# A change to a kernel

A Trainium2 kernel in raw Bass. Each change is traced through the code before it is run; then its result is given, and at the end why.

## The inputs

From the reference program:

~~~python
kernel_name = 'mk_xattn_ffn_d2_seqx_r4_8a31a8'
~~~

The reference program's inputs, by name, type and shape:

~~~text
x: float32 [16, 256, 256]
ctx_768: float32 [16, 256, 192]
mask_BxS_bk0: bool [16, 256]
L0_xattn_q_w: float32 [256, 256]
L0_xattn_q_b: float32 [256]
L0_xattn_kv_w: float32 [192, 512]
L0_xattn_kv_b: float32 [512]
L0_xattn_proj_w: float32 [256, 256]
L0_xattn_proj_b: float32 [256]
L0_ffn_w_gate: float32 [704, 256]
L0_ffn_w_up: float32 [704, 256]
L0_ffn_w_down: float32 [256, 704]
L1_xattn_Wq: float32 [256, 256]
L1_xattn_Wkv: float32 [512, 192]
L1_ffn_ternary_weight: int32 [256, 256]
L1_ffn_bias: float32 [256]
L1_ffn_act_scale: float32 []
~~~

## The kernel

This version passes the check below. Parts that the changes do not touch are left out, as marked.

~~~python
from contextlib import ExitStack
import concourse.bass as bass
from concourse import mybir
F32 = mybir.dt.float32
F16 = mybir.dt.float16
I32 = mybir.dt.int32
U8 = mybir.dt.uint8
ALU = mybir.AluOpType
ACT = mybir.ActivationFunctionType
AX_X = mybir.AxisListType.X
P = 128
B, N, C = 16, 256, 256
CC = 192
H, D = 16, 16
I = 704
BLK = 16
T = N // P
KC = C // P
CK = CC // 2
IC = 6
IP = IC * P
GC = I // 2
HB = 32
ROWS = 4 * D
MROW = 96
MSC = 64.0
SCALE = float(D) ** -0.5
EPS = 1e-5
WS = 64.0
HS = 16.0
# ... lines 31 to 39 stand in the diff
    amax, scale, inv, t1, sh, scaled, sh16, sl16 = [c[:, 0:n] for c in sc]
    wide = lambda a: a.rearrange("p (b k) -> p b k", k=BLK)
    rep = lambda a: a.unsqueeze(2).to_broadcast([P, n, BLK])
    vec = nc.vector
    s_amax = step(vec.tensor_reduce(amax, wide(src), AX_X, ALU.max, apply_absolute_value=True))
    need(s_amax)
    s_scale = step(vec.tensor_scalar(scale, amax, 1.0 / 6.0, 1e-12, ALU.mult, ALU.max))
    need(s_scale)
    s_inv = step(vec.reciprocal(inv, scale))
    s_scaled = step(vec.tensor_scalar(scaled, scale, gain, None, ALU.mult))
    need(s_inv)
    s_xn = step(vec.tensor_tensor(wide(f0), wide(src), rep(inv), ALU.mult))
    need(s_scaled)
    s_t1 = step(vec.scalar_tensor_tensor(t1, scaled, 2.0 ** 15 + 1, scaled, ALU.mult, ALU.subtract))
# ... lines 54 to 70 left out
def two_layers(nc, x, ctx_768, mask, q_w, q_b, kv_w, kv_b, proj_w, proj_b, w_gate, w_up, w_down,
# ... lines 72 to 75 left out
    with ExitStack() as ctx:
        sems = {}
        def sem(name):
            if name not in sems:
                sems[name] = ctx.enter_context(nc.semaphore(name))
            return sems[name]
        def sb(name, shape, dt=F32, stack=ctx):
            return stack.enter_context(nc.sbuf_tensor(name, shape, dt))
        banks = ctx.enter_context(nc.psum_tensor("banks", [P, 8, 512], F32))
        bank = lambda n: banks[:, n, :]
        ident = sb("ident", [P, P])
        ident16 = sb("ident16", [P, P], F16)
        w_q0 = sb("w_q0", [P, 2, KC, C], F16)
        w_q1 = sb("w_q1", [P, 2, KC, C], F16)
        w_pj = sb("w_pj", [P, 2, KC, C], F16)
        w_kv0 = sb("w_kv0", [CK + 1, 2, 2, 2 * C], F16)
        w_kv1 = sb("w_kv1", [CK, 2, 2, 2 * C], F16)
        w_gu = sb("w_gu", [P, 2, KC, 2 * I], F16)
        w_dn = sb("w_dn", [P, 2, IC, C], F16)
        w_t = sb("w_t", [P, KC, C], F16)
        qb = sb("qb", [P, 2])
        pb = sb("pb", [P, C])
        b1 = sb("b1", [P, C])
# ... lines 99 to 104 stand in the diff
        v1_next = sb("v1_next", [P, T, C])
        xb = sb("xb", [P, T, C])
        x1 = sb("x1", [P, T, C])
        x2 = sb("x2", [P, T, C])
        oT = sb("oT", [P, 4, N])
# ... lines 110 to 113 left out
        PER = {"x_loaded": 16, "c_loaded": 16, "m_loaded": 16, "scores_ready": 32, "max_taken": 32,
               "sT_filled": 32, "probs_ready": 32, "pv_done": 8, "o_bank_read": 4,
               "hq_ready": 2, "hid_ready": 4, "o0_rsum": 2, "o1_rsum": 2, "x3_ready": 2, "out_stored": 16, "dve_chain": 40}
        for n in range(SHARED):
            PER[f"misc_filled{n}"] = PER[f"misc_read{n}"] = len(MISC) // SHARED
        for l in (0, 1):
            PER[f"q_stored{l}"] = PER[f"k_stored{l}"] = 16
            PER[f"q_stack{l}"] = PER[f"k_stack{l}"] = 64
            PER[f"m_stack{l}"] = 32
        for s in "PFQL":
            PER[f"{s}_stats"] = PER[f"{s}_mv"] = PER[f"{s}_y"] = 2
# ... lines 125 to 131 stand in the diff
            nat_pj = sb("nat_pj", [P, KC, C], F32, own)
            nat_q1 = sb("nat_q1", [P, KC, C], F32, own)
            nat_kv0 = sb("nat_kv0", [CK + 1, 2, 2 * C], F32, own)
            nat_kv1 = sb("nat_kv1", [P, 4, CC], F32, own)
            nat_gu = [sb(f"nat_gu{n}", [P, IC, C], F32, own) for n in (0, 1)]
# ... lines 137 to 139 left out
            g0 = sb("setup_f0", [P, IC * C], F32, own)
            g1 = sb("setup_f1", [P, IC * C], F32, own)
            g16 = sb("setup_r", [P, IC * C], F16, own)
            parts = sb("setup_parts", [P, 2, IC * C], F16, own)
# ... lines 144 to 147 left out
            def _(sp):
# ... lines 149 to 151 left out
                for name, dst, src in (
                    ("gu0", nat_gu[0][:, 0:IC - 1, :], w_gate[0:whole, :].rearrange("(c p) n -> p c n", p=P)),
                    ("gu0", nat_gu[0][0:I - whole, IC - 1, :], w_gate[whole:I, :]),
                    ("gu1", nat_gu[1][:, 0:IC - 1, :], w_up[0:whole, :].rearrange("(c p) n -> p c n", p=P)),
                    ("gu1", nat_gu[1][0:I - whole, IC - 1, :], w_up[whole:I, :]),
# ... lines 157 to 160 left out
                    ("kv0", nat_kv0[0:CK, :, :], kv_w.rearrange("(c p) n -> p c n", p=CK)),
                    ("kv0", nat_kv0[CK:CK + 1, 0, :], kv_b.unsqueeze(0)),
# ... lines 163 to 165 left out
                    ("vec", b1[:, :], bias1.partition_broadcast(P)),
                    ("vec", asc[:, :], act_scale.partition_broadcast(P)),
                ):
# ... lines 169 to 174 stand in the diff
                             ).then_inc(sem("k_dram_zeroed"), 16)
                sp.wait_ge(sem("k_dram_zeroed"), 16)
                sp.wait_ge(sem("nat_vec"), 64)
            @block.gpsimd
            def _(pool):
                nc.gpsimd.memset(nat_gu[0][:, IC - 1, :], 0.0).then_inc(sem("nat_zeroed"), 1)
                nc.gpsimd.memset(nat_gu[1][:, IC - 1, :], 0.0).then_inc(sem("nat_zeroed"), 1)
# ... lines 182 to 210 left out
            def _(dve):
# ... lines 212 to 220 left out
                def split(w, nat):
                    link(nc.vector.tensor_copy(w[:, 0, :, :], nat))
                    nc.vector.tensor_tensor(w[:, 1, :, :], nat, w[:, 0, :, :], ALU.subtract)
# ... lines 224 to 244 left out
                for n in range(3):
# ... lines 246 to 248 left out
                    fp4_quantize(nc, step, need, src, IC * C // BLK, qsc, g0[:, :], g1[:, :], g16[:, :],
                                 parts[:, 0, :], parts[:, 1, :], WS).then_inc(sem("parts_ready"), 1)
# ... lines 251 to 262 left out
            def _(pe):
                pe.wait_ge(sem("ident_ready"), 2)
                pe.wait_ge(sem("nat_q1"), 16)
                for c in range(KC):
                    for o in range(KC):
                        last = nc.tensor.transpose(bank(0)[:, c * C + o * P:c * C + (o + 1) * P],
                                                   nat_q1[:, o, c * P:(c + 1) * P], ident[:, :])
                last.then_inc(sem("tr32_ready"), 1)
                pe.wait_ge(sem("nat_kv1"), 16)
                for c in range(2):
                    for o in range(4):
                        last = nc.tensor.transpose(banks[0:CK, 1 + c, o * P:(o + 1) * P],
                                                   nat_kv1[:, o, c * CK:(c + 1) * CK], ident[:, :])
                    last.then_inc(sem("tr32_ready"), 1)
                pe.wait_ge(sem("nat_tf_ready"), 1)
                for c in range(KC):
                    for o in range(KC):
                        last = nc.tensor.transpose(bank(3)[:, c * C + o * P:c * C + (o + 1) * P],
                                                   nat_tf[:, o, c * P:(c + 1) * P], ident[:, :])
                last.then_inc(sem("tr32_ready"), 1)
                for n in range(3):
                    pe.wait_ge(sem("parts_ready"), n + 1)
                    for p in range(2):
                        for k in range(2):
                            t16 = bank(4 + (n * 4 + p * 2 + k) % 4).bitcast(F16)
                            for c in range(IC):
                                at = (c * KC + k) * P if n < 2 else (k * IC + c) * P
# ... lines 290 to 297 stand in the diff
        p_yT = sb("p_yT", [P, 2, KC, N], F16)
        q_parts = [sb(f"q_parts{l}", [P, 2, 2, N], F16) for l in (0, 1)]
        k_parts = [sb(f"k_parts{l}", [P, 2, 2, N], F16) for l in (0, 1)]
        negmax = [sb(f"negmax{l}", [P, T, H]) for l in (0, 1)]
        m_parts = [sb(f"m_parts{l}", [P, T, 2, H], F16) for l in (0, 1)]
        m_T = [sb(f"m_T{l}", [2 * H, N], F16) for l in (0, 1)]
        probs = sb("probs", [P, 8, T * N])
        rsum = sb("rsum", [P, T, H])
        o_n = sb("o_n", [P, T, C])
        o_nT = sb("o_nT", [P, 2, KC, N], F16)
        f_y = sb("f_y", [P, T, C])
# ... lines 309 to 315 stand in the diff
        hqT = sb("hqT", [P, 2, IC, N], F16)
        q_y = sb("q_y", [P, T, C])
        q_yT = sb("q_yT", [P, 2, KC, N], F16)
# ... lines 319 to 322 left out
        l_xT = sb("l_xT", [P, KC, N], F16)
# ... lines 324 to 330 left out
        def ready(eng, name, i, k=None):
            per = PER[name]
            eng.wait_ge(sem(name), i * per + (per if k is None else k))
            if eng is nc.sync:
                settle(eng)
        def before(eng, name, i):
            eng.wait_ge(sem(name), i * PER[name])
            if eng is nc.sync:
                settle(eng)
        def settle(eng):
            eng.sem_inc(sem("settled"), 1)
        def bank_of(name):
            return 5 + MISC.index(name) % SHARED
# ... lines 344 to 346 left out
        def filled(ins, name):
            ins.then_inc(sem(f"misc_filled{MISC.index(name) % SHARED}"), 1)
        def wait_filled(eng, name, i):
            at = MISC.index(name)
            ready(eng, f"misc_filled{at % SHARED}", i, at // SHARED + 1)
        def read(ins, name):
            ins.then_inc(sem(f"misc_read{MISC.index(name) % SHARED}"), 1)
        def wait_read(eng, name, i):
            at = MISC.index(name)
            ready(eng, f"misc_read{at % SHARED}", i, at // SHARED + 1)
        O_BANK = 4
        block = ctx.enter_context(nc.Block())
        @block.sync
        def _(sp):
            def store_parts(which, l):
                parts, dram = (q_parts, q_dram) if which == "q" else (k_parts, k_dram)
                sp.dma_start(dram[l].rearrange("c (m h) d t -> (h d) c m t", m=2),
                             parts[l][:, :, :, :]).then_inc(sem(f"{which}_stored{l}"), 16)
            def fill_stack(which, l):
                dram, dst = (q_dram, 0) if which == "q" else (k_dram, 1)
                for s in range(4):
                    c = s // 2 if which == "q" else s % 2
                    sp.dma_start(stacks[l][dst][s * D:(s + 1) * D, :, :],
                                 dram[l][c].rearrange("h d t -> d h t")).then_inc(sem(f"{which}_stack{l}"), 16)
            def load_max(l):
                for c in range(2):
# ... lines 373 to 385 stand in the diff
                before(sp, "m_f_ready", i)
                before(sp, "Q_rstd_m", i)
                with nc.allow_non_contiguous_dma(reason="256 bytes"):
                    sp.dma_start(m_in[:, :], mask[((i + B - 3) & (B - 1)), :].rearrange("(t p) -> p t", p=P)
                                 ).then_inc(sem("m_loaded"), 16)
                ready(sp, "k_stack1", i)
                ready(sp, "k_part_lo1", i)
                store_parts("k", 1)
                ready(sp, "k_part_lo0", i)
                before(sp, "k_stack0", i)
                store_parts("k", 0)
                ready(sp, "k_stored0", i)
                ready(sp, "pv_done", i, 4)
                fill_stack("k", 0)
                ready(sp, "q_part_lo0", i)
                before(sp, "q_stack0", i)
                store_parts("q", 0)
                ready(sp, "q_stored0", i)
                fill_stack("q", 0)
# ... lines 405 to 419 stand in the diff
                sp.wait_ge(sem(f"q_stored{l}"), 16 * (PASSES + 1))
        @block.tensor
        def _(pe):
            def transpose32(name, src, rows, i):
                wait_free(pe, name, i)
                for c in range(2):
                    for t in range(T):
                        last = nc.tensor.transpose(
                            banks[0:rows, bank_of(name), c * N + t * P:c * N + (t + 1) * P],
                            src[:, t, c * rows:(c + 1) * rows], ident[:, :])
                filled(last, name)
            def transpose16(name, srcs, rows, i):
                wait_free(pe, name, i)
                t16 = bank(bank_of(name)).bitcast(F16)
                for n, s in enumerate(srcs):
                    last = nc.tensor.transpose(t16[0:rows, n * P:(n + 1) * P], s, ident16[:, :])
                filled(last, name)
            def product(dst, a, b, chunks):
                terms = [(p_a, p_b, c) for c in chunks for p_a, p_b in ((0, 0), (1, 0), (0, 1))]
                for n, (p_a, p_b, c) in enumerate(terms):
                    last = nc.tensor.matmul(dst, a(p_a, c), b(p_b, c), start=(n == 0), stop=(n == len(terms) - 1))
                return last
            def features(name, w, xT, rows, i):
                wait_free(pe, name, i)
                for m in range(2):
                    last = product(bank(bank_of(name))[:, m * N:(m + 1) * N],
                                   lambda p, c: w[0:rows[c], p, c, m * P:(m + 1) * P],
                                   lambda p, c: xT[0:rows[c], p, c, :], range(2))
                filled(last, name)
            def tokens(name, xT, w, rows, at, i):
                wait_free(pe, name, i)
                for t in range(T):
                    last = product(bank(bank_of(name))[:, t * C:(t + 1) * C],
                                   lambda p, c: xT[0:rows[c], p, c, t * P:(t + 1) * P],
                                   lambda p, c: w[0:rows[c], p, c, at:at + C], range(len(rows)))
# ... lines 455 to 465 stand in the diff
            def scores_t(l, g, i):
                for h in range(4 * g, 4 * g + 4):
                    ready(pe, "probs_ready", i, l * H + h - 1)
                    for c in range(T):
                        last = nc.tensor.matmul(bank(2 + h % 2)[:, c * N:(c + 1) * N],
                                                stacks[l][1][0:MROW + 2, h, c * P:(c + 1) * P],
                                                stacks[l][0][0:MROW + 2, h, :], start=True, stop=True)
                    last.then_inc(sem("sT_filled"), 1)
            def values(l, g, i):
                ready(pe, "probs_ready", i, l * H + 4 * g + 4)
                if g % 2 == 0:
                    ready(pe, "o_bank_read", i, 2 * l + g // 2)
                for c in range(T):
                    for j in range(4):
                        h = 4 * g + j
                        last = nc.tensor.matmul(bank(O_BANK)[j * HB:(j + 1) * HB, (g % 2) * N:(g % 2 + 1) * N],
                                                v_aug[l][:, c, h, :], probs[:, h % 8, c * N:(c + 1) * N],
                                                start=(c == 0), stop=(c == T - 1), skip_group_check=True)
                last.then_inc(sem("pv_done"), 1)
            def o_rows(name, t, i):
                wait_free(pe, name, i)
                for g in range(4):
                    last = nc.tensor.transpose(bank(bank_of(name))[:, g * P:(g + 1) * P],
                                               oT[:, g, t * P:(t + 1) * P], ident[:, :])
                filled(last, name)
            def hidden_t(t, i):
                for p in range(2):
                    transpose16(f"HT{t}" + "hl"[p], [hq[:, t, p, c * P:(c + 1) * P] for c in range(IC)], P, i)
            def gate_up(t, c, i):
                for name, off in ((f"G{t}{c}", 0), (f"U{t}{c}", I)):
                    wait_free(pe, name, i)
                    last = product(bank(bank_of(name))[:, 0:GC],
                                   lambda p, k: f_qT[:, p, k, t * P:(t + 1) * P],
                                   lambda p, k: w_gu[:, p, k, off + c * GC:off + (c + 1) * GC], range(KC))
                    filled(last, name)
            def max_t(name, l, i):
                ready(pe, f"m_parts_ready{l}", i)
# ... lines 503 to 534 stand in the diff
                wait_free(pe, "LF", i)
                for t in range(T):
                    for c in range(KC):
                        last = nc.tensor.matmul(bank(bank_of("LF"))[:, t * C:(t + 1) * C],
# ... lines 539 to 591 stand in the diff
            def exp(l, g, i):
                for h in range(4 * g, 4 * g + 4):
                    at = l * H + h
                    ready(act, "sT_filled", i, at + 1)
                    if h % 4 == 0:
                        ready(act, "pv_done", i, l * 4 + g - 1)
                    nc.scalar.activation(probs[:, h % 8, :], bank(2 + h % 2), ACT.Exp, scale=SCALE
                                         ).then_inc(sem("probs_ready"), 1)
            def copy_o(l, half, i):
                wait_filled(act, "OT1" if l else "RO1", i)
                ready(act, "pv_done", i, 4 * l + 2 * half + 2)
                nc.scalar.activation(oT[:, 2 * half:2 * half + 2, :],
                                     bank(O_BANK).rearrange("p (g n) -> p g n", g=2), ACT.Copy
                                     ).then_inc(sem("o_bank_read"), 1)
            def halves(name, rows=P):
                return banks[0:rows, bank_of(name), :].rearrange("p (c n) -> p c n", c=2)
            def hi_and_full(name, hi, rows, i):
                wait_filled(act, name, i)
                nc.scalar.activation(hi, halves(name, rows), ACT.Copy)
                read(nc.scalar.activation(full[name][0:rows, :, :], halves(name, rows), ACT.Copy), name)
            def copy16(name, dst, src, i):
                wait_filled(act, name, i)
                read(nc.scalar.activation(dst, src(bank(bank_of(name)).bitcast(F16)), ACT.Copy), name)
            def hidden_T(t, i):
                for p in range(2):
                    copy16(f"HT{t}" + "hl"[p], hqT[:, p, :, t * P:(t + 1) * P],
                           lambda b: b[:, 0:IP].rearrange("p (c n) -> p c n", c=IC), i)
            def silu_of(t, c, i):
                ready(act, "hid_ready", i, 2 * t + c - 1)
                wait_filled(act, f"G{t}{c}", i)
# ... lines 622 to 646 stand in the diff
                    for m in range(2):
# ... lines 648 to 674 stand in the diff
                copy_o(1, 1, i)
        @block.gpsimd
        def _(pool):
            def norm(s, dst, i, factor=None):
                x_ = {"P": x_in, "F": x1, "Q": x2, "L": x3}[s]
                ready(pool, f"{s}_mv", i)
                settle(pool)
                nc.gpsimd.tensor_scalar(var_eps[s][:, :], mean_var[s][:, :, 1], EPS, None, ALU.add
                                        ).then_inc(sem(f"{s}_ve"), 1)
                nc.gpsimd.tensor_scalar(neg_mean[s][:, :], mean_var[s][:, :, 0], -1.0, None, ALU.mult
# ... lines 685 to 697 left out
                for t in range(T):
                    nc.gpsimd.tensor_scalar(dst[:, t, :], x_[:, t, :], neg_mean[s][:, t:t + 1], r[:, t:t + 1],
                                            ALU.add, ALU.mult).then_inc(sem(f"{s}_y"), 1)
            def lo_of(name, lo, hi, rows, ready_name, i):
                wait_read(pool, name, i)
                nc.gpsimd.tensor_tensor(lo, full[name][0:rows, :, :], hi, ALU.subtract
                                        ).then_inc(sem(ready_name), 1)
            with pool.Fori(1, PASSES + 1) as i:
                before(pool, "pv_done", i)
                settle(pool)
                nc.gpsimd.tensor_copy(v_aug[1][:, :, :, 0:D],
# ... lines 709 to 737 stand in the diff
            def statistics(s, src, i):
                for t in range(T):
                    nc.vector.bn_stats(stats[s][:, t, :], src[:, t, :]).then_inc(sem(f"{s}_stats"), 1)
                for t in range(T):
                    ready(dve, f"{s}_stats", i, t + 1)
                    settle(dve)
# ... lines 744 to 765 stand in the diff
                nc.vector.reciprocal(rsum[:, t, :], o[:, :, D]).then_inc(sem(f"o{l}_rsum"), 1)
                ready(dve, f"o{l}_rsum", i, t + 1)
                read(nc.vector.tensor_tensor(o_n[:, t, :].rearrange("p (h d) -> p h d", h=H), o[:, :, 0:D],
                                             rsum[:, t, :].unsqueeze(2).to_broadcast([P, H, D]), ALU.mult), name)
            def hidden(t, c, i):
                wait_read(dve, f"G{t}{c}", i)
                wait_filled(dve, f"U{t}{c}", i)
                ins = nc.vector.scalar_tensor_tensor(hid[:, t, c * GC:(c + 1) * GC],
                                                     bank(bank_of(f"U{t}{c}"))[:, 0:GC], 1.0 / WS,
                                                     silu[:, c, :], ALU.mult, ALU.mult)
                read(ins, f"U{t}{c}")
                wait_read(dve, f"U{t}{c}", i)
                dve.sem_inc(sem("hid_ready"), 1)
            with dve.Fori(1, PASSES + 1) as i:
# ... lines 780 to 785 left out
                def quantize_hidden(t):
                    fp4_quantize(nc, step, need, hid[:, t, :], I // BLK, qsc, f0[:, :], f1[:, :], r16[:, :],
# ... lines 788 to 847 stand in the diff
        "L1_xattn_Wkv", "L1_ffn_ternary_weight", "L1_ffn_bias", "L1_ffn_act_scale"]
def kernel(**inputs):
# ... lines 850 to 867 left out
~~~

## The check

Each version is built for the chip and then run in the instruction-level simulator with its race detector on. The run must end, and the outputs must be finite and agree with the reference within bounds. A version can fail by a data race, a semaphore race, a deadlock, NaN or inf, wrong values, a read of memory that it has not written, or a refusal by the build. The simulator fills memory that was never written with NaN and refuses most reads of bytes that still belong to an earlier tile.

## Change 1, to the kernel above

~~~diff
--- before.py
+++ after.py
@@ -31,9 +31,10 @@
 LAG = 3
 PASSES = B + LAG
 MAGIC = 1.5 * 2.0 ** 23
-MISC = """RO0 RO1 K1 V1 CT PX PK PV PQ HT0h HT0l XI LF OT0 OT1 OX HT1h HT1l DN PJ QX Q1 PM FT
-          G00 U00 G01 U01 QM G10 U10 G11 U11""".split()
+MISC = """K1 V1 CT PX RO0 RO1 PK PQ HT0h HT0l PV OT0 OT1 HT1h HT1l OX DN XI LF PJ QX Q1 FT
+          G00 U00 G01 U01 G10 U10 G11 U11 QM PM""".split()
 SHARED = 3
+MAXIMA = [(0, n) for n in range(8)] + [(1, n) for n in range(16)] + [(0, n) for n in range(8, 16)]
 assert len(MISC) % SHARED == 0
 def fp4_quantize(nc, step, need, src, blocks, sc, f0, f1, r16, hi, lo, gain):
     n = blocks
@@ -99,6 +100,8 @@
         asc = sb("asc", [P, 1])
         asc_inv = sb("asc_inv", [P, 1])
         minus_half = sb("minus_half", [P, T])
+        x_in = sb("x_in", [P, T, C])
+        c_in = sb("c_in", [P, T, CC])
         ctxT = sb("ctxT", [CK + 1, 2, 2, N], F16)
         stacks = [[sb(f"{a}_stack{l}", [P, H, N], F16) for a in "qk"] for l in (0, 1)]
         v_aug = [sb(f"v_aug{l}", [P, T, H, HB]) for l in (0, 1)]
@@ -125,7 +128,7 @@
             PER[f"{s}_nm"] = PER[f"{s}_ve"] = PER[f"{s}_rstd"] = 1
         once = ("ctxT_lo k_part_lo1 p_yT_lo k_part_lo0 q_part_lo0 o_nT_lo f_q_ready l_x_ready m_f_ready "
                 "m_part_hi0 m_part_hi1 m_parts_ready0 m_parts_ready1 v_aug1_ready x3b_ready xb_ready "
-                "Q_rstd_m L_rstd_m q_yT_hi q_part_hi1")
+                "Q_rstd_m L_rstd_m q_yT_lo q_part_lo1")
         PER.update((name, 1) for name in once.split())
         with ExitStack() as own:
             nat_q0 = sb("nat_q0", [P, KC, C], F32, own)
@@ -169,6 +172,10 @@
                     sp.dma_start(dst, src).then_inc(sem("nat_" + name), 16)
                 with nc.allow_non_contiguous_dma(reason="256 biases, once"):
                     sp.dma_start(qb[:, :], q_b.rearrange("(c p) -> p c", p=P)).then_inc(sem("nat_vec"), 16)
+                sp.dma_start(x_in[:, :, :], x[0, :, :].rearrange("(t p) c -> p t c", p=P)
+                             ).then_inc(sem("x_loaded"), 16)
+                sp.dma_start(c_in[:, :, :], ctx_768[0, :, :].rearrange("(t p) c -> p t c", p=P)
+                             ).then_inc(sem("c_loaded"), 16)
                 sp.wait_ge(sem("zeros_ready"), 1)
                 sp.dma_start(k_dram[1].rearrange("c h d t -> (c h d t)").rearrange("(p n) -> p n", p=P),
                              stacks[1][0][:, 0:4, :].rearrange("p h n -> p (h n)")
@@ -290,8 +297,6 @@
                                 last = nc.tensor.transpose(t16[:, c * P:(c + 1) * P],
                                                            parts[:, p, at:at + P], ident16[:, :])
                             last.then_inc(sem("tr16_ready"), 1)
-        x_in = sb("x_in", [P, T, C])
-        c_in = sb("c_in", [P, T, CC])
         m_in = sb("m_in", [P, T], U8)
         m_f = sb("m_f", [P, T])
         p_y = sb("p_y", [P, T, C])
@@ -309,7 +314,7 @@
         f_q = sb("f_q", [P, 2, T, C], F16)
         f_qT = sb("f_qT", [P, 2, KC, N], F16)
         silu = sb("silu", [P, 2, GC])
-        full = {n: sb(f"full_{n}", [P, 2, N]) for n in ("K1", "CT", "PX", "PK", "PQ", "OX")}
+        full = {n: sb(f"full_{n}", [P, 2, N]) for n in ("K1", "CT", "PX", "PK", "PQ", "OX", "QX", "Q1")}
         f0 = sb("f0", [P, I])
         f1 = sb("f1", [P, I])
         r16 = sb("r16", [P, I], F16)
@@ -373,13 +378,6 @@
                     sp.dma_start(stacks[l][0][MROW + c:MROW + c + 1, :, :],
                                  m_T[l][c * H:(c + 1) * H, :]).then_inc(sem(f"m_stack{l}"), 16)
             with sp.Fori(1, PASSES + 1) as i:
-                before(sp, "xb_ready", i)
-                before(sp, "P_y", i)
-                sp.dma_start(x_in[:, :, :], x[((i + B - 1) & (B - 1)), :, :].rearrange("(t p) c -> p t c", p=P)
-                             ).then_inc(sem("x_loaded"), 16)
-                before(sp, "ctxT_lo", i)
-                sp.dma_start(c_in[:, :, :], ctx_768[((i + B - 1) & (B - 1)), :, :].rearrange("(t p) c -> p t c", p=P)
-                             ).then_inc(sem("c_loaded"), 16)
                 before(sp, "pv_done", i)
                 before(sp, "k_stored1", i)
                 fill_stack("k", 1)
@@ -405,15 +403,22 @@
                 wait_read(sp, "LF", i)
                 sp.dma_start(out[((i + B - 4) & (B - 1)), :, :].rearrange("(t p) c -> p t c", p=P),
                              res[:, :, :]).then_inc(sem("out_stored"), 16)
-                wait_read(sp, "Q1", i)
+                ready(sp, "q_part_lo1", i)
                 before(sp, "q_stack1", i)
                 store_parts("q", 1)
+                ready(sp, "q_stored1", i)
+                fill_stack("q", 1)
+                ready(sp, "xb_ready", i)
+                sp.dma_start(x_in[:, :, :], x[(i & (B - 1)), :, :].rearrange("(t p) c -> p t c", p=P)
+                             ).then_inc(sem("x_loaded"), 16)
+                sp.dma_start(c_in[:, :, :], ctx_768[(i & (B - 1)), :, :].rearrange("(t p) c -> p t c", p=P)
+                             ).then_inc(sem("c_loaded"), 16)
+                wait_read(sp, "QM", i)
+                load_max(1)
                 wait_read(sp, "PM", i)
                 load_max(0)
-                ready(sp, "q_stored1", i)
-                fill_stack("q", 1)
-                wait_read(sp, "QM", i)
-                load_max(1)
+            sp.wait_ge(sem("x_loaded"), 16 * (PASSES + 2))
+            sp.wait_ge(sem("c_loaded"), 16 * (PASSES + 2))
             sp.wait_ge(sem("out_stored"), 16 * (PASSES + 1))
             for l in (0, 1):
                 sp.wait_ge(sem(f"k_stored{l}"), 16 * (PASSES + 1))
@@ -455,11 +460,11 @@
                 filled(last, name)
             def scores(l, n, i):
                 t, pair = n % T, n // T
-                at = l * 16 + n
+                at = MAXIMA.index((l, n))
                 ready(pe, "max_taken", i, at - 1)
                 for k in range(2):
                     h = 2 * pair + k
-                    last = nc.tensor.matmul(bank(n % 2)[:, k * N:(k + 1) * N],
+                    last = nc.tensor.matmul(bank(at % 2)[:, k * N:(k + 1) * N],
                                             stacks[l][0][0:MROW, h, t * P:(t + 1) * P],
                                             stacks[l][1][0:MROW, h, :], start=True, stop=True)
                 last.then_inc(sem("scores_ready"), 1)
@@ -503,32 +508,40 @@
                 transpose16(name, [m_parts[l][:, t, :, :].rearrange("p c h -> p (c h)") for t in range(T)],
                             2 * H, i)
             with pe.Fori(1, PASSES + 1) as i:
+                features("K1", w_kv1, ctxT, (CK, CK), i)
+                tokens("V1", ctxT, w_kv1, (CK, CK), C, i)
                 before(pe, "m_stack0", i)
                 scores_t(0, 0, i)
-                before(pe, "o_bank_read", i)
-                o_rows("RO0", 0, i)
-                o_rows("RO1", 1, i)
-                before(pe, "ctxT_lo", i)
-                features("K1", w_kv1, ctxT, (CK, CK), i)
-                scores_t(0, 1, i)
-                values(0, 0, i)
-                tokens("V1", ctxT, w_kv1, (CK, CK), C, i)
                 ready(pe, "c_loaded", i)
                 transpose32("CT", c_in, CK, i)
                 ready(pe, "P_y", i)
                 transpose32("PX", p_y, P, i)
+                before(pe, "o_bank_read", i)
+                o_rows("RO0", 0, i)
+                o_rows("RO1", 1, i)
+                scores_t(0, 1, i)
+                values(0, 0, i)
+                ready(pe, "ctxT_lo", i)
+                features("PK", w_kv0, ctxT, (CK + 1, CK), i)
                 scores_t(0, 2, i)
                 values(0, 1, i)
-                ready(pe, "ctxT_lo", i)
-                features("PK", w_kv0, ctxT, (CK + 1, CK), i)
-                tokens("PV", ctxT, w_kv0, (CK + 1, CK), C, i)
+                ready(pe, "p_yT_lo", i)
+                features("PQ", w_q0, p_yT, (P, P), i)
                 scores_t(0, 3, i)
                 values(0, 2, i)
-                ready(pe, "p_yT_lo", i)
-                features("PQ", w_q0, p_yT, (P, P), i)
-                values(0, 3, i)
                 ready(pe, "hq_ready", i, 1)
                 hidden_t(0, i)
+                values(0, 3, i)
+                tokens("PV", ctxT, w_kv0, (CK + 1, CK), C, i)
+                ready(pe, "o_bank_read", i, 2)
+                o_rows("OT0", 0, i)
+                o_rows("OT1", 1, i)
+                ready(pe, "hq_ready", i, 2)
+                hidden_t(1, i)
+                wait_read(pe, "OT1", i)
+                transpose32("OX", o_n, P, i)
+                wait_read(pe, "HT1l", i)
+                tokens("DN", hqT, w_dn, (P,) * IC, 0, i)
                 ready(pe, "l_x_ready", i)
                 transpose16("XI", [l_x[:, t, c * P:(c + 1) * P] for c in range(KC) for t in range(T)], P, i)
                 wait_read(pe, "XI", i)
@@ -539,53 +552,44 @@
                                                 l_xT[:, c, t * P:(t + 1) * P],
                                                 w_t[:, c, :], start=(c == 0), stop=(c == KC - 1))
                 filled(last, "LF")
-                ready(pe, "o_bank_read", i, 2)
-                o_rows("OT0", 0, i)
-                o_rows("OT1", 1, i)
-                wait_read(pe, "OT1", i)
-                transpose32("OX", o_n, P, i)
-                ready(pe, "hq_ready", i, 2)
-                hidden_t(1, i)
+                ready(pe, "o_nT_lo", i)
+                tokens("PJ", o_nT, w_pj, (P, P), 0, i)
                 ready(pe, "k_stack0", i)
                 ready(pe, "q_stack0", i)
                 for n in range(4):
                     scores(0, n, i)
-                wait_read(pe, "HT1l", i)
-                tokens("DN", hqT, w_dn, (P,) * IC, 0, i)
+                ready(pe, "Q_y", i)
+                transpose32("QX", q_y, P, i)
                 for n in range(4, 8):
                     scores(0, n, i)
-                ready(pe, "o_nT_lo", i)
-                tokens("PJ", o_nT, w_pj, (P, P), 0, i)
-                for n in range(8, 12):
-                    scores(0, n, i)
-                ready(pe, "Q_y", i)
-                transpose32("QX", q_y, P, i)
-                for n in range(12, 16):
-                    scores(0, n, i)
-                wait_read(pe, "QX", i)
+                ready(pe, "q_yT_lo", i)
                 features("Q1", w_q1, q_yT, (P, P), i)
-                max_t("PM", 0, i)
                 ready(pe, "f_q_ready", i)
                 transpose16("FT", [f_q[:, p, t, c * P:(c + 1) * P] for p in range(2) for c in range(KC)
                                    for t in range(T)], P, i)
                 wait_read(pe, "FT", i)
-                gate_up(0, 0, i)
                 ready(pe, "k_stack1", i)
-                ready(pe, "q_stack1", i)
-                for n in range(8):
-                    scores(1, n, i)
-                gate_up(0, 1, i)
-                for n in range(8, 16):
-                    scores(1, n, i)
+                for k in range(4):
+                    gate_up(k // 2, k % 2, i)
+                    if k == 0:
+                        ready(pe, "q_stack1", i)
+                    for n in range(4 * k, 4 * k + 4):
+                        scores(1, n, i)
+                for n in range(8, 12):
+                    scores(0, n, i)
                 max_t("QM", 1, i)
-                gate_up(1, 0, i)
-                gate_up(1, 1, i)
+                for n in range(12, 16):
+                    scores(0, n, i)
                 ready(pe, "m_stack1", i)
                 ready(pe, "v_aug1_ready", i)
                 scores_t(1, 0, i)
-                for g in range(1, 4):
-                    scores_t(1, g, i)
-                    values(1, g - 1, i)
+                scores_t(1, 1, i)
+                values(1, 0, i)
+                max_t("PM", 0, i)
+                scores_t(1, 2, i)
+                values(1, 1, i)
+                scores_t(1, 3, i)
+                values(1, 2, i)
                 values(1, 3, i)
         @block.scalar
         def _(act):
@@ -622,25 +626,19 @@
                 read(nc.scalar.activation(silu[:, c, :], bank(bank_of(f"G{t}{c}"))[:, 0:GC], ACT.Silu,
                                           scale=1.0 / WS), f"G{t}{c}")
             with act.Fori(1, PASSES + 1) as i:
-                exp(0, 0, i)
                 before(act, "k_stored1", i)
                 hi_and_full("K1", k_parts[1][:, 0, :, :], P, i)
-                exp(0, 1, i)
                 wait_filled(act, "V1", i)
                 ready(act, "v_aug1_ready", i)
                 read(nc.scalar.activation(v1_next[:, :, :], halves("V1"), ACT.Copy), "V1")
+                exp(0, 0, i)
                 hi_and_full("CT", ctxT[0:CK, 0, :, :], CK, i)
                 hi_and_full("PX", p_yT[:, 0, :, :], P, i)
+                exp(0, 1, i)
+                before(act, "k_stored0", i)
+                hi_and_full("PK", k_parts[0][:, 0, :, :], P, i)
                 exp(0, 2, i)
                 copy_o(0, 0, i)
-                before(act, "k_stored0", i)
-                hi_and_full("PK", k_parts[0][:, 0, :, :], P, i)
-                exp(0, 3, i)
-                ready(act, "pv_done", i, 4)
-                wait_filled(act, "PV", i)
-                read(nc.scalar.activation(v_aug[0][:, :, :, 0:D],
-                                          bank(bank_of("PV")).rearrange("p (t h d) -> p t h d", t=T, h=H),
-                                          ACT.Copy), "PV")
                 before(act, "q_stored0", i)
                 wait_filled(act, "PQ", i)
                 for dst in (q_parts[0][:, 0, :, :], full["PQ"]):
@@ -648,27 +646,28 @@
                         ins = nc.scalar.activation(dst[:, m, :], bank(bank_of("PQ"))[:, m * N:(m + 1) * N],
                                                    ACT.Identity, bias=qb[:, m:m + 1])
                 read(ins, "PQ")
+                exp(0, 3, i)
                 hidden_T(0, i)
                 copy_o(0, 1, i)
+                wait_filled(act, "PV", i)
+                read(nc.scalar.activation(v_aug[0][:, :, :, 0:D],
+                                          bank(bank_of("PV")).rearrange("p (t h d) -> p t h d", t=T, h=H),
+                                          ACT.Copy), "PV")
+                hidden_T(1, i)
+                hi_and_full("OX", o_nT[:, 0, :, :], P, i)
                 copy16("XI", l_xT[:, :, :].rearrange("p c n -> p (c n)"), lambda b: b[:, 0:KC * N], i)
-                hi_and_full("OX", o_nT[:, 0, :, :], P, i)
-                hidden_T(1, i)
-                wait_filled(act, "QX", i)
-                nc.scalar.activation(q_yT[:, 0, :, :], halves("QX"), ACT.Copy).then_inc(sem("q_yT_hi"), 1)
+                hi_and_full("QX", q_yT[:, 0, :, :], P, i)
                 before(act, "q_stored1", i)
-                wait_filled(act, "Q1", i)
-                nc.scalar.activation(q_parts[1][:, 0, :, :], halves("Q1"), ACT.Copy).then_inc(sem("q_part_hi1"), 1)
+                hi_and_full("Q1", q_parts[1][:, 0, :, :], P, i)
+                copy16("FT", f_qT[:, :, :, :].rearrange("p a c n -> p (a c n)"), lambda b: b, i)
+                for k in range(4):
+                    silu_of(k // 2, k % 2, i)
+                before(act, "m_stack1", i)
+                copy16("QM", m_T[1][:, :], lambda b: b[0:2 * H, 0:N], i)
+                exp(1, 0, i)
+                exp(1, 1, i)
                 before(act, "m_stack0", i)
                 copy16("PM", m_T[0][:, :], lambda b: b[0:2 * H, 0:N], i)
-                copy16("FT", f_qT[:, :, :, :].rearrange("p a c n -> p (a c n)"), lambda b: b, i)
-                silu_of(0, 0, i)
-                silu_of(0, 1, i)
-                before(act, "m_stack1", i)
-                copy16("QM", m_T[1][:, :], lambda b: b[0:2 * H, 0:N], i)
-                silu_of(1, 0, i)
-                silu_of(1, 1, i)
-                exp(1, 0, i)
-                exp(1, 1, i)
                 exp(1, 2, i)
                 copy_o(1, 0, i)
                 exp(1, 3, i)
@@ -709,29 +708,31 @@
                                       v1_next[:, :, :].rearrange("p t (h d) -> p t h d", h=H)
                                       ).then_inc(sem("v_aug1_ready"), 1)
                 norm("P", p_y, i)
+                lo_of("K1", k_parts[1][:, 1, :, :], k_parts[1][:, 0, :, :], P, "k_part_lo1", i)
+                lo_of("CT", ctxT[0:CK, 1, :, :], ctxT[0:CK, 0, :, :], CK, "ctxT_lo", i)
+                lo_of("PX", p_yT[:, 1, :, :], p_yT[:, 0, :, :], P, "p_yT_lo", i)
+                lo_of("PK", k_parts[0][:, 1, :, :], k_parts[0][:, 0, :, :], P, "k_part_lo0", i)
                 wait_read(pool, "RO1", i)
                 for t in range(T):
                     nc.gpsimd.tensor_tensor(x3[:, t, :], x2[:, t, :], o_n[:, t, :], ALU.add
                                             ).then_inc(sem("x3_ready"), 1)
-                lo_of("K1", k_parts[1][:, 1, :, :], k_parts[1][:, 0, :, :], P, "k_part_lo1", i)
-                lo_of("CT", ctxT[0:CK, 1, :, :], ctxT[0:CK, 0, :, :], CK, "ctxT_lo", i)
+                lo_of("PQ", q_parts[0][:, 1, :, :], q_parts[0][:, 0, :, :], P, "q_part_lo0", i)
                 norm("L", l_y, i, asc_inv[:, 0:1].to_broadcast([P, T]))
-                lo_of("PX", p_yT[:, 1, :, :], p_yT[:, 0, :, :], P, "p_yT_lo", i)
+                lo_of("OX", o_nT[:, 1, :, :], o_nT[:, 0, :, :], P, "o_nT_lo", i)
                 for t in range(T):
                     ins = nc.gpsimd.tensor_tensor(x3b[:, t, :], x3[:, t, :], b1[:, :], ALU.add)
                 ins.then_inc(sem("x3b_ready"), 1)
-                lo_of("PK", k_parts[0][:, 1, :, :], k_parts[0][:, 0, :, :], P, "k_part_lo0", i)
-                lo_of("PQ", q_parts[0][:, 1, :, :], q_parts[0][:, 0, :, :], P, "q_part_lo0", i)
-                lo_of("OX", o_nT[:, 1, :, :], o_nT[:, 0, :, :], P, "o_nT_lo", i)
                 ready(pool, "m_loaded", i)
                 settle(pool)
                 nc.gpsimd.tensor_copy(m_f[:, :], m_in[:, :]).then_inc(sem("m_f_ready"), 1)
                 ready(pool, "m_f_ready", i)
                 norm("Q", q_y, i, m_f[:, :])
                 norm("F", f_y, i)
+                lo_of("QX", q_yT[:, 1, :, :], q_yT[:, 0, :, :], P, "q_yT_lo", i)
                 for t in range(T):
                     ins = nc.gpsimd.tensor_tensor(xb[:, t, :], x_in[:, t, :], pb[:, :], ALU.add)
                 ins.then_inc(sem("xb_ready"), 1)
+                lo_of("Q1", q_parts[1][:, 1, :, :], q_parts[1][:, 0, :, :], P, "q_part_lo1", i)
         @block.vector
         def _(dve):
             chain = [0]
@@ -744,22 +745,19 @@
                     nc.vector.bn_aggr(mean_var[s][:, t, :], stats[s][:, t, :]).then_inc(sem(f"{s}_mv"), 1)
             def maxima(l, n, i):
                 t, pair = n % T, n // T
-                ready(dve, "scores_ready", i, l * 16 + n + 1)
+                at = MAXIMA.index((l, n))
+                ready(dve, "scores_ready", i, at + 1)
                 nc.vector.tensor_reduce(negmax[l][:, t, 2 * pair:2 * pair + 2],
-                                        bank(n % 2).rearrange("p (h k) -> p h k", h=2), AX_X, ALU.max,
+                                        bank(at % 2).rearrange("p (h k) -> p h k", h=2), AX_X, ALU.max,
                                         negate=True).then_inc(sem("max_taken"), 1)
             def max_parts(l, i):
-                ready(dve, "max_taken", i, 16 + 16 * l)
+                ready(dve, "max_taken", i, MAXIMA.index((l, 15)) + 1)
                 nc.vector.tensor_scalar(m_parts[l][:, :, 0, :], negmax[l][:, :, :], 1.0 / MSC, None, ALU.mult
                                         ).then_inc(sem(f"m_part_hi{l}"), 1)
                 ready(dve, f"m_part_hi{l}", i)
                 nc.vector.scalar_tensor_tensor(m_parts[l][:, :, 1, :], negmax[l][:, :, :], 1.0 / MSC,
                                                m_parts[l][:, :, 0, :], ALU.mult, ALU.subtract
                                                ).then_inc(sem(f"m_parts_ready{l}"), 1)
-            def lo_of(name, lo, hi, hi_ready, i):
-                ready(dve, hi_ready, i)
-                read(nc.vector.tensor_tensor(
-                    lo, bank(bank_of(name)).rearrange("p (c n) -> p c n", c=2), hi, ALU.subtract), name)
             def outputs(name, t, l, i):
                 wait_filled(dve, name, i)
                 o = bank(bank_of(name)).rearrange("p (h c) -> p h c", c=HB)
@@ -788,60 +786,50 @@
                                  hq[:, t, 0, 0:I], hq[:, t, 1, 0:I], HS).then_inc(sem("hq_ready"), 1)
                 ready(dve, "x_loaded", i)
                 statistics("P", x_in, i)
+                quantize_hidden(0)
                 for t in range(T):
                     outputs(f"RO{t}", t, 1, i)
-                quantize_hidden(0)
+                quantize_hidden(1)
                 ready(dve, "x3_ready", i)
                 statistics("L", x3, i)
-                quantize_hidden(1)
+                for t in range(T):
+                    outputs(f"OT{t}", t, 0, i)
                 ready(dve, "L_y", i)
                 need(step(nc.vector.tensor_scalar(l_y[:, :, :], l_y[:, :, :], MAGIC, -MAGIC, ALU.add, ALU.add)))
                 nc.vector.tensor_scalar(l_x[:, :, :], l_y[:, :, :], -127.0, 127.0, ALU.max, ALU.min
                                         ).then_inc(sem("l_x_ready"), 1)
+                wait_filled(dve, "DN", i)
+                read(nc.vector.scalar_tensor_tensor(
+                    x2[:, :, :].rearrange("p t c -> p (t c)"), bank(bank_of("DN")), 1.0 / (WS * HS),
+                    x1[:, :, :].rearrange("p t c -> p (t c)"), ALU.mult, ALU.add), "DN")
+                wait_read(dve, "DN", i)
+                statistics("Q", x2, i)
                 wait_filled(dve, "LF", i)
                 ready(dve, "x3b_ready", i)
                 before(dve, "out_stored", i)
                 read(nc.vector.scalar_tensor_tensor(
                     res[:, :, :].rearrange("p t c -> p (t c)"), bank(bank_of("LF")), asc[:, 0:1],
                     x3b[:, :, :].rearrange("p t c -> p (t c)"), ALU.mult, ALU.add), "LF")
-                for t in range(T):
-                    outputs(f"OT{t}", t, 0, i)
-                for n in range(4):
-                    maxima(0, n, i)
-                wait_filled(dve, "DN", i)
-                read(nc.vector.scalar_tensor_tensor(
-                    x2[:, :, :].rearrange("p t c -> p (t c)"), bank(bank_of("DN")), 1.0 / (WS * HS),
-                    x1[:, :, :].rearrange("p t c -> p (t c)"), ALU.mult, ALU.add), "DN")
-                wait_read(dve, "DN", i)
-                statistics("Q", x2, i)
-                for n in range(4, 8):
-                    maxima(0, n, i)
                 wait_filled(dve, "PJ", i)
                 read(nc.vector.tensor_tensor(x1[:, :, :], xb[:, :, :],
                                              bank(bank_of("PJ")).rearrange("p (t c) -> p t c", t=T), ALU.add), "PJ")
                 wait_read(dve, "PJ", i)
                 statistics("F", x1, i)
-                for n in range(8, 12):
+                for n in range(8):
                     maxima(0, n, i)
-                lo_of("QX", q_yT[:, 1, :, :], q_yT[:, 0, :, :], "q_yT_hi", i)
-                for n in range(12, 16):
-                    maxima(0, n, i)
-                max_parts(0, i)
-                lo_of("Q1", q_parts[1][:, 1, :, :], q_parts[1][:, 0, :, :], "q_part_hi1", i)
                 ready(dve, "F_y", i)
                 fp4_quantize(nc, step, need, f_y[:, :, :].rearrange("p t c -> p (t c)"), T * C // BLK, qsc,
                              f0[:, 0:T * C], f1[:, 0:T * C], r16[:, 0:T * C],
                              f_q[:, 0, :, :].rearrange("p t c -> p (t c)"),
                              f_q[:, 1, :, :].rearrange("p t c -> p (t c)"), 1.0).then_inc(sem("f_q_ready"), 1)
-                for n in range(8):
-                    maxima(1, n, i)
-                hidden(0, 0, i)
-                hidden(0, 1, i)
+                for k in range(4):
+                    for n in range(4 * k, 4 * k + 4):
+                        maxima(1, n, i)
+                    hidden(k // 2, k % 2, i)
+                max_parts(1, i)
                 for n in range(8, 16):
-                    maxima(1, n, i)
-                max_parts(1, i)
-                hidden(1, 0, i)
-                hidden(1, 1, i)
+                    maxima(0, n, i)
+                max_parts(0, i)
                 assert chain[0] == PER["dve_chain"], chain[0]
 _INS = ["x", "ctx_768", "mask_BxS_bk0", "L0_xattn_q_w", "L0_xattn_q_b", "L0_xattn_kv_w", "L0_xattn_kv_b",
         "L0_xattn_proj_w", "L0_xattn_proj_b", "L0_ffn_w_gate", "L0_ffn_w_up", "L0_ffn_w_down", "L1_xattn_Wq",
~~~

### Trace

1. Hunks in order.
 - `MISC` is reordered (33 names, banks 5 to 7) and `MAXIMA` is new (32 pairs).
 - `x_in`, `c_in` are allocated earlier. `once` gains `q_yT_lo`, `q_part_lo1` and loses the two `_hi` names.
 - Setup SP preloads x[0] and ctx[0]. `full` gains QX and Q1.
 - In the SP loop, the x/c loads move to the tail with index `i & 15`. Q1 is stored and filled earlier, QM comes before PM, and final waits are added.
 - `scores`/`maxima` use `at = MAXIMA.index(...)` and bank `at % 2`.
 - The PE, ACT, Pool and DVE orders are rewritten. The QX/Q1 low parts move from DVE to Pool.

2. MISC indices: K1 0, V1 1, CT 2, PX 3, RO0 4, RO1 5, PK 6, PQ 7, HT0h 8, HT0l 9, PV 10, OT0 11, OT1 12, HT1h 13, HT1l 14, OX 15, DN 16, XI 17, LF 18, PJ 19, QX 20, Q1 21, FT 22, G00 to U11 23 to 30, QM 31, PM 32. The length is 33 and 33 % 3 = 0. The PE loop fills in exactly this order, hidden_t(1) before OX and DN before XI included. Fill counts therefore match names. `wait_free` is left out; its callers fit a wait for the reader of index a-3. With that, reads on one semaphore are chained even where ACT and DVE alternate (12 DVE, 15 ACT, 18 DVE).

3. Are the score banks safe? PE issues (0,0..7), (1,0..15), (0,8..15), so at = 0..7, 8..23, 24..31. DVE takes the maxima in the same order. `ready(pe, "max_taken", i, at - 1)` means at-2, the last user of that bank, was taken. At a new trip, at=0 waits 32i-1, which covers old index 30 on bank 0. `max_parts(1)` waits 24 and `max_parts(0)` waits 32: exactly their last entries.

4. Do the input counts work? `ready(dve, "x_loaded", i)` at i=1 asks 32. The loop base implies a prime of 16 (line left out), and the preload adds 16. Trip 1 loads x[1] for trip 2, trip 10 loads x[10], trip 19 loads x[3] and is unused. The final total is 16+16+19*16 = 336 = 16*(19+2). A partial DMA count cannot meet a wait, since only full totals are asked.

5. Can the new x/c load overwrite live data? `ready(sp, "xb_ready", i)` follows Pool's xb, the last reader of `x_in`. norm P is earlier on Pool, and DVE's statistics precede P_mv. For `c_in`, PE's CT transposes precede ACT's read, then Pool's lo_of("CT"), then xb. The removed P_y and ctxT_lo waits are covered by this chain. The early allocation only adds 3584 bytes per partition to setup. `full` adds 4096 to the main phase. The main sum is about 193 KiB against 208, so the space is there.

6. K1 at trip top lost `before(pe, "ctxT_lo", i)`. Who orders the low part? PE passed `ready(pe, "ctxT_lo", i-1)` before PK, which asks the same value i. At i=1 the buffer holds its setup contents (initialisation left out), as the old order also read.

7. `v_aug[0]` lost `ready(act, "pv_done", i, 4)`. `copy_o(0, 1)` directly ahead asks 0+2+2 = 4, and PV is filled after values(0,3) on PE. Nothing is uncovered.

8. New Pool low parts. `full["QX"]` and q_yT hi are written by ACT under those names, then `wait_read(pool, "QX")`, subtract, `q_yT_lo`, which PE awaits before Q1. Reuse of full QX: PE filled Q1 of the previous trip only after q_yT_lo, and ACT waited on that fill. Full Q1: `before(act, "q_stored1", i)`, and the store waits for `q_part_lo1`. Both operands are SBUF, legal for GpSimd since the QX and Q1 results in PSUM are read only by ACT; the Trainium skill's PSUM page forbids GpSimd there.

9. Deadlock in the first half. PE K1, V1, scores_t(0,0); ACT K1, V1, exp(0,0): matches. P_y needs DVE statistics at trip start. RO0/RO1 need DVE only after quantize_hidden(0), which waits on nothing later. Pool's lo PK ahead of RO1: PE's PK needs ctxT_lo and PX's read, both earlier. exp(0,2) needs pv_done 1, issued before PK. copy_o(0,0) needs pv_done 2, and PE reaches values(0,1) before PQ. values(0,2) needs o_bank_read 1, given. OT0 needs 2, given after HT0. HT1l needs OT0 read: DVE awaits x3_ready first, and Pool reaches x3 after PK.

10. Middle. XI needs l_x_ready, from norm L, after PQ's low part. PJ needs DN read and lo OX, both ahead. QX needs norm Q; Q_mv comes before DVE's maxima. FT needs f_q_ready, after maxima(0,0..7), whose scores PE has issued. LF's result needs x3b, after lo OX. No cycle appears.

11. Second half. q_stack1 needs Pool's last lo_of and SP's store, while PE stands after G00/U00; SP's LF wait is already met. G10 needs U00 read by hidden(0,0), after maxima(1,0..3), issued. U10 needs G01 read, with silu awaiting hid_ready 0. scores(0,10) at 26 needs max_taken 25; DVE takes it after max_parts(1), needing no more from PE. QM needs m_parts_ready1; SP then loads m_stack1 before waiting for PM. PM is read by ACT after exp(1,1), which PE fed before PM. exp(1,2) needs pv_done 5, already issued.

12. Overwrites across stages. x2 is rewritten at DN after x3_ready, and norm Q of the previous trip is before F_y, which DVE awaited. OT's o_n follows x3_ready. xb is rewritten after norm F, so after x1 consumed the old xb. DN still uses the old x1, as PJ follows it. load_max(0) writes rows from 96 up, read only by scores_t(0), finished this trip; the next trip waits on m_stack0. stacks[0] fills wait pv_done 4. hq is rewritten after last trip's DN. `dve_chain` still counts the same two hidden quantizations, f_q and l_y.

13. No fault was met. The riskiest new access is the tail reload of `x_in`/`c_in` on one wait; `ready(sp, "xb_ready", i)` with Pool's program order closes it. Residual doubt sits in the left-out priming lines beside the preload. The forecast is a pass.

Verdict before the run: it passes the check (chance of passing: 77 in 100).

### Result

The version failed with a semaphore race.

~~~text
SemaphoreRace: The program ends on core 0 but no engine of the core is ordered after these semaphore increments. Wait for each on core 0 before the program ends (a plain Pool drain also waits for Pool's own DMAs):
  semaphore $126 m_stack0: SP (I-596) (incremented it to 624), SP (I-597) (incremented it to 640)
~~~

## Trying a fix

The message names two DMA increments that SP issued on `m_stack0`, to 624 and to 640. `load_max(0)` issues two DMAs of 16 a trip, so 19 trips and the 32 that the loop base implies (priming line likely left out) give 32 * 20 = 640: these are the last trip's pair. PE and ACT ask `m_stack0` only through `before`, at most 32 * 19 = 608, and the closing waits of SP do not name it. Before the change, `load_max(0)` preceded `load_max(1)`, and PE's `ready(pe, "m_stack1", i)` likely ordered them through later packets on the same rings. Placing `load_max(0)` last removed that cover. The repair needs a closing wait for the full 640; SP's tail keeps the new order. Its neighbours `m_stack1` and `q_stack1` are awaited by PE in the trip, `x_loaded` and `c_loaded` at the end.

~~~diff
--- before.py
+++ after.py
@@ -420,4 +420,5 @@
             sp.wait_ge(sem("x_loaded"), 16 * (PASSES + 2))
             sp.wait_ge(sem("c_loaded"), 16 * (PASSES + 2))
+            sp.wait_ge(sem("m_stack0"), 32 * (PASSES + 1))
             sp.wait_ge(sem("out_stored"), 16 * (PASSES + 1))
             for l in (0, 1):
~~~

SP ends only after `m_stack0` holds 640, so both named increments are ordered before the end. The count equals the value in the message, so the wait can be met, and no increment follows it. The wait stands after the loop and cannot close a cycle inside a trip. What remains is a fault that the end-of-program report hid, such as wrong values from the new order; the trace offers no sign of one. Chance of passing: 88 in 100.

The patched version passed the check.

The run confirms that the one added wait closes the reported race and that no further fault stood behind it; the patched version was not run on a chip. The patch cures the fault: it waits for real completion of the last pair. It gives up none of the new order. The priming of 32 was inferred from the loop base, since its line is left out, and the message's 640 less 19 * 32 bears it out.

## Why change 1 failed

Each trip's load on `m_stack0` is awaited in the following trip, and trip 19 has no following trip. The rule that decides the case, that every DMA increment must be ordered before the program ends, comes from the message.

The passing kernel had no closing wait either. Its likely protection was the awaited `load_max(1)` behind the pair: the Trainium skill's DMA page says that a semaphore increment lands only after every earlier write from that SDMA engine.

The last pair fills stack rows that no later trip reads, so no output depends on it. Whether increments outstanding at program end harm a chip is not run.

The trace in hindsight. Step 12 looked at the place and passed over it: "the next trip waits on m_stack0". It assumed that a next trip always exists, while `sp.Fori(1, PASSES + 1)` ends at i = 19.

Step 4 did the end-of-program sum for `x_loaded` and `c_loaded` only. Step 1 noted "QM comes before PM", but no step asked which DMA SP now issues last, or which wait covers it. Running that sum for every semaphore that a DMA of SP's loop increments, against the printed tail waits and the `before`/`ready` forms, shows `m_stack0` alone with neither a `ready` for the current trip nor a tail wait.

Step 4's reason "A partial DMA count cannot meet a wait, since only full totals are asked" is also false in general. The Trainium skill's DMA page warns that two DMAs in flight on one semaphore can fill a count early. For `x_loaded` the safety comes from each load being awaited by DVE before the next is issued, through `xb_ready`.

To carry over. When a change reorders SP's DMAs at the tail of a loop, compare the final value of each semaphore that they increment with the largest wait on it; one consumed only through a next-trip `before` needs a wait after the loop, unless something else that is awaited is ordered after its last increments, and a DMA that is now the queue's last has no later DMA to give that order.
